# A change to a kernel

A Trainium2 kernel in raw Bass. Each change is traced through the code before it is run; then its result is given, and at the end why.

## The inputs

The reference program's inputs, by name, type and shape:

~~~text
x: float32 [128, 128, 384]
adj: float32 [128, 128, 128]
L0_gnn_Wl: float32 [2, 384, 384]
L0_gnn_bl: float32 [2, 384]
L0_gnn_Ws: float32 [2, 384, 384]
L0_gnn_bs: float32 [2, 384]
L0_gnn_Wr: float32 [2, 384, 384]
L0_gnn_br: float32 [2, 384]
L0_gnn_ln_w: float32 [2, 384]
L0_gnn_ln_b: float32 [2, 384]
L0_ffn_enc_w: float32 [384, 64]
L0_ffn_enc_b: float32 [64]
L0_ffn_sw_w: float32 [64, 8]
L0_ffn_sw_b: float32 [8]
L0_ffn_w1: float32 [8, 384, 64]
L0_ffn_b1: float32 [8, 64]
L0_ffn_w2: float32 [8, 64, 384]
L0_ffn_b2: float32 [8, 384]
~~~

## The kernel

This version passes the check below. Parts that the changes do not touch are left out, as marked.

~~~python
from contextlib import ExitStack
import numpy as np
import concourse.bass as bass
from concourse import mybir
F32 = mybir.dt.float32
F32R = mybir.dt.float32r
I32 = mybir.dt.int32
U32 = mybir.dt.uint32
ALU = mybir.AluOpType
ACT = mybir.ActivationFunctionType
AX_X = mybir.AxisListType.X
P = 128
# ... lines 13 to 18 left out
def build(nc, x, adj, Wl, bl, Ws, bs, Wr, br, ln_w, ln_b,
          enc_w, enc_b, sw_w, sw_b, w1, b1, w2, b2, out):
    B, S, D = x.shape
    L = Wl.shape[0]
    C = D // P
    E, _, R = w1.shape
    TOKENS = B * S
# ... lines 26 to 32 left out
    BATCH = 4
    RING = 8
    FRONT, ROUNDER = TILE, float(1 << 23)
    assert S == P and D == C * P and C == 3 and L == 2 and 2 * R == P and B % RING == 0 and CAP % P == 0
# ... lines 37 to 39 left out
    with ctx:
# ... lines 41 to 47 left out
        bank = [ctx.enter_context(nc.psum_tensor(f"bank{k}", [P, 512], F32)) for k in range(8)]
# ... lines 49 to 70 left out
        ends_done, tiles_ready = sem("ends_done"), sem("tiles_ready")
        gnn_ctx = ExitStack()
        with gnn_ctx:
# ... lines 74 to 108 left out
            rows = sb("rows", [P, RING, WORDS], F32, gnn_ctx)
# ... lines 110 to 125 left out
            ones = sb("ones", [P, P], F32, gnn_ctx)
            earlier = sb("earlier", [P, P], F32, gnn_ctx)
# ... lines 128 to 138 left out
            one_hot = sb("one_hot", [P, BATCH, E], F32, gnn_ctx)
            counts = ring_sb(2, "counts", [P, BATCH + 1, E])
# ... lines 141 to 146 left out
            for name, shape in (("bases", [P, E]), ("held", [P, E]), ("rough", [P, E]), ("rounded", [P, E]),
                                ("tiles_of", [P, E]), ("lower", [P, E, E]), ("lower_tiles", [P, E, E]),
                                ("tiles_upto", [P, E]), ("behind", [P, E]), ("skipped", [P, E]), ("skip", [P, 1]),
                                ("expert", [P, 1]), ("expert_at_most", [P, 1]), ("experts", [P, E + 1]),
                                ("ends", [P, E + 1]), ("own_end", [P, E + 1]), ("end", [P, 1]), ("number", [P, 1]),
                                ("straight", [P, 1]), ("twice", [P, 1]), ("twice_wide", [P, P]), ("position", [P, T]), ("in_expert", [P, 1]), ("in_buckets", [P, 1]), ("row", [P, 1])):
                per_tile[name] = sb(f"per_tile_{name}", shape, F32, gnn_ctx)
            x_loaded = [sem(f"x_loaded{k}") for k in range(2)]
            xres_loaded = sem("xres_loaded")
            adj_loaded = [sem(f"adj_loaded{k}") for k in range(ADJS)]
            x1_bn_done, x1_stats_done, x1_eps_added, x1_rstd_done, x1_scale_ready = map(sem, (
                "x1_bn_done", "x1_stats_done", "x1_eps_added", "x1_rstd_done", "x1_scale_ready"))
            x1T_done, x1T_copied, logits_done, rows_taken, logits_turned, logits_read = map(sem, (
                "x1T_done", "x1T_copied", "logits_done", "rows_taken", "logits_turned", "logits_read"))
            picks_built = sem("picks_built")
            neg_ready, lowest_done, below_ready, odds_ready, odds_sum_done, prob_ready = map(sem, (
                "neg_ready", "lowest_done", "below_ready", "odds_ready", "odds_sum_done", "prob_ready"))
            key_done, best_done, one_hot_ready = map(sem, ("key_done", "best_done", "one_hot_ready"))
            carried, first_added, second_added, third_added, counts_ready = map(sem, (
                "carried", "first_added", "second_added", "third_added", "counts_ready"))
            places_done, placed_done, dest_done, ids_done, ids_moved, dest_ready = map(sem, (
                "places_done", "placed_done", "dest_done", "ids_done", "ids_moved", "dest_ready"))
            table, table_done, table_turned = map(sem, ("table", "table_done", "table_turned"))
            bias_loaded = sem("bias_loaded")
            ln1_bn_done, ln1_stats_done = sem("ln1_bn_done"), sem("ln1_stats_done")
            ln1_eps_added, ln1_rstd_done, ln1_scale_ready = sem("ln1_eps_added"), sem("ln1_rstd_done"), sem("ln1_scale_ready")
            h0_ready = sem("h0_ready")
            hT_done, hThi_ready, hTlo_ready = map(sem, ("hT_done", "hThi_ready", "hTlo_ready"))
            own_done, max_done, negmax_ready, exp_done = map(sem, ("own_done", "max_done", "negmax_ready", "exp_done"))
            delta_ready, own_ready, deltaT_done, deltaThi_ready, deltaTlo_ready = map(sem, (
                "delta_ready", "own_ready", "deltaT_done", "deltaThi_ready", "deltaTlo_ready"))
            uphi_ready, downhi_ready, uplo_ready, downlo_ready = map(sem, (
                "uphi_ready", "downhi_ready", "uplo_ready", "downlo_ready"))
            denom_done, denomsq_done = map(sem, ("denom_done", "denomsq_done"))
            opened = sem("opened")
            selfseed_ready, leftseed_ready, rightseed_ready = map(sem, ("selfseed_ready", "leftseed_ready", "rightseed_ready"))
            left_done, right_done, ctx_done = map(sem, ("left_done", "right_done", "ctx_done"))
            seed_cleared = sem("seed_cleared")
            selfterm_ready, lefthi_ready, leftlo_ready, righthi_ready, rightlo_ready = map(sem, (
                "selfterm_ready", "lefthi_ready", "leftlo_ready", "righthi_ready", "rightlo_ready"))
            bn_done, stats_done, eps_added, scale_ready, centred, tail_done, relu_done = map(sem, (
                "bn_done", "stats_done", "eps_added", "scale_ready", "centred", "tail_done", "relu_done"))
            x1_ready = sem("x1_ready")
            hT_bank, turned_bank, score_bank = bank[0], bank[1], bank[7]
            left_bank, right_bank, own_bank = bank[2], bank[3], bank[4]
            ctx_banks = (bank[5], bank[6])
            setup_bank = bank[1]
            EXPO, TURNED = slice(P, 2 * P), slice(0, P)
            SLOT = (slice(0, P), slice(P + D, P + D + P))
            WINDOW = (slice(0, P + D), slice(P, P + D + P))
            SCORES = (slice(0, P), slice(D, P + D))
            SELF = (slice(P, P + D), slice(0, D))
            TURNED_X1, TURNED_X1_LAST = slice(2 * P, 4 * P), slice(3 * P, 4 * P)
            PART = P // BATCH
# ... lines 201 to 207 stand in the diff
            route_parts = setup_bank[:, C * P:C * P + (C + 1) * E]
            weight_banks = (bank[4], bank[5], bank[6])
            LAG = 2
            UNITS = L * B
            FIRST, LAST = LAG + 1 + 3 * RING, B - 2 - ADJS
            assert RING % ADJS == 0 and FIRST % 2 == 1
            TURN_LAG, LOGIT_LAG, CHOICE_LAG, PLACE_LAG, SCATTER_LAG = LAG + 2, LAG + 3, LAG + 4, LAG + 5, LAG + 6
            def place(s, l):
                if l == 0:
                    return s if isinstance(s, int) and s < LAG else s * 2 - LAG
                return s + B if isinstance(s, int) and s + LAG >= B else s * 2 + (LAG + 1)
            def known(s, l, key):
                return None if isinstance(s, int) and not 0 <= s < B else (s, l, key)
            def around(i, key, half):
                if half == 0:
                    return (known(i, 0, key), known(i - 1 - LAG, 1, key - 1 - LAG) or known(i - 1, 0, key - 1),
                            known(i - LAG, 1, key - LAG) or known(i + 1, 0, key + 1))
                return (known(i - LAG, 1, key - LAG), known(i, 0, key) or known(i - 1 - LAG, 1, key - 1 - LAG),
                        known(i + 1, 0, key + 1) or known(i + 1 - LAG, 1, key + 1 - LAG))
            def second(i, key, half):
                if isinstance(i, int) and i < LAG:
                    return known(i + 1 - LAG, 1, key + 1 - LAG) or known(i + 2, 0, key + 2)
                if half == 0:
                    return known(i + 1, 0, key + 1) or known(i + 1 - LAG, 1, key + 1 - LAG)
                return (known(i + 1 - LAG, 1, key + 1 - LAG) if known(i + 1, 0, key + 1)
                        else known(i + 2 - LAG, 1, key + 2 - LAG))
            def slots(i, key):
                for half in range(2):
                    u, w, v = around(i, key, half)
                    if u or (isinstance(i, int) and i == B + LAG and half == 0):
                        yield half, u, w, v, second(i, key, half) if u else None
                    else:
                        yield half, None, None, None, None
            def number(u, half):
                n = place(u[0], u[1])
                return n, n % 2 if isinstance(n, int) else half
            def later(n):
                return not isinstance(n, int) or n > 0
            def steps(eng, step):
                for i in range(0, B + SCATTER_LAG):
                    step(i, i)
            def sample(i, key, lag):
                return None if isinstance(i, int) and not 0 <= i - lag < B else (i - lag, (key - lag) % RING)
            def batch_end(i, key, lag):
                s = sample(i, key, lag)
                return s if s and s[1] % BATCH == BATCH - 1 else None
            def leaving(i, key, half):
                for back in range(2):
                    end = batch_end(i, key, SCATTER_LAG + back)
                    if end and isinstance(end[0], int) and end[0] == B - 1:
# ... lines 258 to 261 left out
            def passed(i):
                return min(UNITS, UNITS - (B + LAG - i)) if isinstance(i, int) and i >= B else 0
# ... lines 264 to 278 left out
            with nc.Block() as block:
# ... lines 280 to 339 left out
                def _(pe):
                    def turn_h(v, n):
# ... lines 342 to 349 left out
                        for c in range(C):
                            last = pe.transpose(hT_bank[:, c * P:(c + 1) * P], rows[:, c * P:(c + 1) * P], ident[:])
                        last.then_inc(hT_done, 1)
                    def project(o, l, m, k):
                        for c in range(C):
                            hi, lo = own_hi[:, l, c, SLOT[k]], own_lo[:, l, c, SLOT[k]]
                            pe.matmul(o, hi, w_hi(l, m, c), start=False, stop=False, skip_group_check=True)
                            pe.matmul(o, hi, w_lo(l, m, c), start=False, stop=False, skip_group_check=True)
                            last = pe.matmul(o, lo, w_hi(l, m, c), start=False, stop=(c == C - 1), skip_group_check=True)
                        return last
                    def own_products(u, n, k):
# ... lines 361 to 364 left out
                        for c in range(C):
                            hi, lo = own_hi[:, l, c, SLOT[k]], own_lo[:, l, c, SLOT[k]]
                            own_w_hi, own_w_lo = own_hi[:, l, c, WINDOW[k]], own_lo[:, l, c, WINDOW[k]]
                            pe.matmul(own_bank[:], hi, own_w_hi, start=False, stop=False, skip_group_check=True)
                            pe.matmul(own_bank[:], hi, own_w_lo, start=False, stop=False, skip_group_check=True)
                            last = pe.matmul(own_bank[:], lo, own_w_hi, start=False, stop=(c == C - 1), skip_group_check=True)
                        last.then_inc(own_done, 1)
                    def project_left(u, n, k):
                        pe.wait_ge(leftseed_ready, n + 1)
                        project(left_bank[:, 0:D], u[1], 0, k).then_inc(left_done, 1)
# ... lines 375 to 384 left out
                    def aggregate(n, k):
                        o = ctx_banks[k][:, 0:D]
                        pe.wait_ge(selfterm_ready, n + 1)
                        pe.wait_ge(leftlo_ready, n + 1)
                        up_hi, up_lo = deltaT_hi[:, 0:P], deltaT_lo[:, 0:P]
                        down_hi, down_lo = deltaT_hi[:, P:2 * P], deltaT_lo[:, P:2 * P]
                        pe.wait_ge(uphi_ready, n + 1)
                        pe.matmul(o, up_hi, left_hi[:], start=False, stop=False, skip_group_check=True)
                        pe.matmul(o, up_hi, left_lo[:], start=False, stop=False, skip_group_check=True)
                        pe.wait_ge(rightlo_ready, n + 1)
                        pe.wait_ge(downhi_ready, n + 1)
                        pe.matmul(o, down_hi, right_hi[:], start=False, stop=False, skip_group_check=True)
                        pe.matmul(o, down_hi, right_lo[:], start=False, stop=False, skip_group_check=True)
                        pe.wait_ge(uplo_ready, n + 1)
                        pe.matmul(o, up_lo, left_hi[:], start=False, stop=False, skip_group_check=True)
                        pe.wait_ge(downlo_ready, n + 1)
                        pe.matmul(o, down_lo, right_hi[:], start=False, stop=True, skip_group_check=True
                                  ).then_inc(ctx_done, 1)
                    def turn_x1_first(s, k, n):
                        pe.wait_ge(x1_ready, s + 1)
                        pe.wait_ge(deltaTlo_ready, n)
                        if later(s):
                            pe.wait_ge(x1T_copied, s)
                        for c in range(2):
                            pe.transpose(turned_bank[:, (2 + c) * P:(3 + c) * P], rows[:, k, c * P:(c + 1) * P], ident[:])
                    def turn_x1_last(s, k, n):
                        pe.wait_ge(hThi_ready, n)
                        if after(s, 1) and k % BATCH == 0:
                            pe.wait_ge(rows_taken, s)
                        pe.transpose(hT_bank[:, TURNED_X1_LAST], rows[:, k, 2 * P:3 * P], ident[:]).then_inc(x1T_done, 1)
                    def score_bank_free(n, u):
                        if u or n == UNITS:
                            pe.wait_ge(delta_ready, n + 1 if u else n)
                        else:
                            pe.wait_ge(exp_done, n + 1)
                    def logits(s, k, n):
                        pe.wait_ge(route_made, 1)
                        pe.wait_ge(hThi_ready, n)
                        for c in range(C):
                            for t in range(BATCH):
                                last = pe.matmul(logit_rows_of[t * PART:(t + 1) * PART, :], route_w[:, c, :],
                                                 x1T[:, t, c * P:(c + 1) * P],
                                                 start=(c == 0), stop=(c == C - 1), skip_group_check=True)
                        last.then_inc(logits_done, BATCH)
                    def turn_logits(s, k, n):
                        pe.wait_ge(rows_taken, s + 1)
                        pe.wait_ge(picks_built, 2)
                        pe.wait_ge(deltaTlo_ready, n)
                        if after(s, 1):
                            pe.wait_ge(logits_read, s + 1 - BATCH)
                        pe.matmul(logits_of, logit_rows[:], row_picks[:].rearrange("p t e -> p (t e)"),
# ... lines 436 to 443 stand in the diff
                        pe.matmul(places_of, earlier[:], one_hot[:].rearrange("p t e -> p (t e)"), start=True, stop=False)
                        pe.matmul(places_of, ones[:], side[:, 0:BATCH, :].rearrange("p t e -> p (t e)"),
                                  start=False, stop=True).then_inc(places_done, BATCH)
                    def make_router():
                        pe.wait_ge(const_in, 16 * CONST_LOADS)
                        for c in range(C):
                            last = pe.transpose(setup_bank[0:R, c * P:(c + 1) * P], enc_in[:, c, :], ident[:])
                        last.then_inc(encT_done, 1)
                        pe.wait_ge(encT_made, 1)
                        pe.wait_ge(encb_made, 1)
                        for c in range(C):
                            pe.matmul(route_parts[:, c * E:(c + 1) * E], encT[:, c, :], sw_in[:], start=True, stop=True)
                        pe.matmul(route_parts[:, C * E:(C + 1) * E], encb_wide[:], sw_in[:],
                                  start=True, stop=True).then_inc(route_done, 1)
                    def turn_weights(l):
                        pe.wait_ge(wt_in[l], 16 * 3)
                        for m in range(3):
                            for dc in range(C):
                                n = (l * 3 + m) * C + dc
                                if n >= 3:
                                    pe.wait_ge(wT_lo_made, n - 2)
                                for oc in range(C):
                                    last = pe.transpose(weight_banks[n % 3][:, oc * P:(oc + 1) * P],
                                                        stage[:, m, l, oc, dc * P:(dc + 1) * P], ident[:])
                                last.then_inc(wT_done, 1)
                    def open_banks():
                        pe.wait_ge(wT_lo_made, 3 * C * L)
                        pe.wait_ge(wT_hi_made, 3 * C * L)
                        pe.wait_ge(ident_r_made, 1)
                        for b in (left_bank, right_bank, own_bank, *ctx_banks):
                            pe.matmul(b[:, 0:D], ident_r[:], wT_hi[:, 0, 0, 0, :], start=True, stop=True)
                        pe.matmul(own_bank[:, D:D + P], ident_r[:], wT_hi[:, 0, 0, 0, 0:P], start=False, stop=True,
                                  skip_group_check=True).then_inc(opened, 1)
                    def step(i, key):
                        for half, u, _, v, t in slots(i, key):
                            n = passed(i)
                            if u:
                                n, odd = number(u, half)
                                project_left(u, n, odd)
                                project_right(u, n, odd)
                            turning = half == 1 and sample(i, key, TURN_LAG)
                            routed = half == 0 and sample(i, key, LOGIT_LAG)
                            counted = half == 1 and batch_end(i, key, PLACE_LAG)
                            scored = half == 1 and batch_end(i, key, LOGIT_LAG)
                            if routed:
# ... lines 489 to 498 stand in the diff
                                turn_delta(n)
                            if turning:
                                turn_x1_last(*turning, n + 2 if t else UNITS)
                            if t:
                                turn_h(t, n + 2)
                            if v:
                                own_products(v, n + 1, 1 - odd)
                            if u:
                                aggregate(n, odd)
                            if u and isinstance(i, int) and i == 0:
                                make_router()
                    assert C == 3
                    pe.wait_ge(ident_made, 1)
                    turn_h((0, 0, 0), 0)
                    for l in range(L):
                        turn_weights(l)
                    open_banks()
# ... lines 516 to 525 stand in the diff
                                 ).then_inc(table_turned, 1)
                    pe.wait_ge(table_done, 3)
                    pe.matmul(twice_of, per_tile["twice_wide"][0:TILES, :], ident[0:TILES, 0:TILES], start=True, stop=True
                              ).then_inc(table_turned, 1)
                @block.scalar
                def _(act):
                    def exponentials(n, odd):
                        act.wait_ge(negmax_ready, n + 1)
                        if later(n):
                            act.wait_ge(delta_ready, n)
                        act.activation(score_bank[:, EXPO], own_bank[:, SCORES[odd]], ACT.Exp, bias=neg_max[odd][:, 0:1],
                                       scale=float(D) ** -0.5, accum_out=exp_sum[odd][:, 0:1]).then_inc(exp_done, 1)
                    def seed_left(u, n):
                        if later(n):
                            act.wait_ge(leftlo_ready, n)
                            act.wait_ge(lefthi_ready, n)
                        act.copy(left_bank[:, 0:D], bias_rep[0][:, u[1], :]).then_inc(leftseed_ready, 1)
                    def seed_right(u, n):
                        if later(n):
                            act.wait_ge(rightlo_ready, n)
                            act.wait_ge(righthi_ready, n)
                        act.copy(right_bank[:, 0:D], bias_rep[1][:, u[1], :]).then_inc(rightseed_ready, 1)
                    def seed_own(u, n, k):
                        if later(n):
                            act.wait_ge(exp_done, n)
                            act.wait_ge(selfterm_ready, n)
                        else:
                            act.wait_ge(seed_cleared, 2)
                        act.copy(own_bank[:], own_seed[:, u[1], WINDOW[k]]).then_inc(selfseed_ready, 1)
                    def self_term(n, odd):
                        act.wait_ge(own_done, n + 1)
                        act.wait_ge(own_ready, n + 1)
                        if not isinstance(n, int) or n > 1:
                            act.wait_ge(tail_done, n - 1)
                        act.activation(ctx_banks[odd][:, 0:D], own_bank[:, SELF[odd]], ACT.Copy,
                                       scale=sum_own[odd][:, 0:1]).then_inc(selfterm_ready, 1)
                    def normalise_x(s, k):
                        act.wait_ge(ln1_scale_ready, s + 1)
                        if later(s):
                            act.wait_ge(hT_done, place(s - 1, 0) + 1)
                        act.activation(h0[:], x_in[k][:], ACT.Identity, bias=ln1_shift[:, 0:1],
                                       scale=ln1_scale[:, 0:1]).then_inc(h0_ready, 1)
                    def high_left(n):
                        act.wait_ge(left_done, n + 1)
                        if later(n):
                            act.wait_ge(ctx_done, n)
                        act.copy(left_hi[:], left_bank[:, 0:D]).then_inc(lefthi_ready, 1)
                    def high_right(n):
                        act.wait_ge(right_done, n + 1)
# ... lines 575 to 683 left out
                def _(dve):
# ... lines 685 to 701 left out
                    def masked_sums(u, n, odd):
# ... lines 703 to 710 left out
                        dve.tensor_tensor_reduce(delta[:], score_bank[:, EXPO], adj_in[key % ADJS][:], 1.0, 0.0,
# ... lines 712 to 748 left out
                    def low_left(n):
                        dve.wait_ge(lefthi_ready, n + 1)
                        dve.tensor_tensor(left_lo[:], left_bank[:, 0:D], left_hi[:].bitcast(F32), ALU.subtract
# ... lines 752 to 775 left out
                    def x1_stats(s, k):
# ... lines 777 to 781 left out
                        if later(s):
                            dve.wait_ge(x1_scale_ready, s)
                        dve.nop(nofuse=True)
                        dve.bn_aggr(x1_mv[:], x1_bn[:]).then_inc(x1_stats_done, 1)
                    def read_logits(s, k):
# ... lines 787 to 791 left out
                        dve.tensor_tensor(neg_logits[:], logits_of.rearrange("p (t e) -> p t e", e=E),
                                          rows[:, first:first + BATCH, SCALE].unsqueeze(2).broadcast_to([P, BATCH, E]),
                                          ALU.mult).then_inc(logits_read, BATCH)
                        dve.wait_ge(logits_read, s + 1)
                        dve.tensor_tensor(neg_logits[:], neg_logits[:],
                                          route_nb[:].unsqueeze(1).broadcast_to([P, BATCH, E]), ALU.add
                                          ).then_inc(neg_ready, BATCH)
                    def compare_logits(s):
# ... lines 800 to 805 left out
                        dve.tensor_tensor(below[:], neg_logits[:], lowest[:].unsqueeze(2).broadcast_to([P, BATCH, E]),
                                          ALU.subtract).then_inc(below_ready, BATCH)
                    def weigh(s, k):
# ... lines 809 to 812 left out
                        if after(s, 1):
                            dve.wait_ge(one_hot_ready, s + 1 - BATCH)
                        dve.scalar_tensor_tensor(key_of[:], below[:], 0.0,
                                                 rank[:].unsqueeze(1).broadcast_to([P, BATCH, E]),
# ... lines 817 to 819 left out
                    def choose(s):
# ... lines 821 to 823 left out
                        if after(s, 1):
                            dve.wait_ge(dest_done, s + 1 - BATCH)
                            dve.wait_ge(counts_ready, s + 1 - BATCH)
                        dve.tensor_tensor(one_hot[:], key_of[:], best[:].unsqueeze(2).broadcast_to([P, BATCH, E]),
                                          ALU.is_equal).then_inc(one_hot_ready, BATCH)
                    def read_places(s):
                        dve.wait_ge(places_done, s + 1)
                        if after(s, 1):
                            dve.wait_ge(dest_done, s + 1 - BATCH)
                        dve.tensor_tensor(placed[:], places_of.rearrange("p (t e) -> p t e", e=E), one_hot[:], ALU.mult
                                          ).then_inc(placed_done, BATCH)
# ... lines 835 to 842 left out
                    def destinations(s, k):
                        first = k - (BATCH - 1)
                        dve.wait_ge(ids_done, s + 1)
                        dve.wait_ge(placed_done, s + 1)
# ... lines 847 to 861 left out
                    def tile_table():
                        o = {name: t[0:TILES] for name, t in per_tile.items()}
                        dve.wait_ge(ends_done, 1)
                        dve.wait_ge(route_consts_made, 1)
                        dve.tensor_tensor(o["held"], ends_of[0:TILES, :], o["bases"], ALU.subtract).then_inc(table, 1)
                        dve.tensor_copy(o["ends"][:, 0:E], ends_of[0:TILES, :]).then_inc(table, 1)
# ... lines 868 to 875 left out
                        dve.tensor_tensor(o["lower_tiles"], o["lower"],
                                          o["tiles_of"].unsqueeze(1).broadcast_to([TILES, E, E]), ALU.mult
# ... lines 878 to 881 left out
                        dve.tensor_scalar(o["behind"], o["tiles_upto"], o["number"][:, 0:1], None, ALU.is_le
                                          ).then_inc(table, 1)
                        dve.wait_ge(table, 8)
                        dve.tensor_reduce(o["expert"], o["behind"], AX_X, ALU.add).then_inc(table, 1)
                        dve.tensor_tensor_reduce(o["skipped"], o["behind"], o["tiles_of"], 1.0, 0.0, ALU.mult, ALU.add,
# ... lines 887 to 913 left out
                        dve.tensor_scalar(o["twice_wide"], ones[0:TILES, :], o["twice"][:, 0:1], None, ALU.mult
# ... lines 915 to 919 left out
                    def constants():
# ... lines 921 to 928 left out
                        dve.memset(ones[:], 1.0).then_inc(filled, 1)
                        for e in range(E):
                            dve.memset(counts[1][:, BATCH, e:e + 1], float((e * CAP + FRONT) // P)).then_inc(filled, 1)
# ... lines 932 to 951 left out
                    def step(i, key):
                        for half, u, w, v, _ in slots(i, key):
# ... lines 954 to 957 left out
                            chosen = half == 1 and batch_end(i, key, CHOICE_LAG)
# ... lines 959 to 1000 left out
                            if chosen:
                                choose(chosen[0])
# ... lines 1003 to 1014 left out
                    def first_steps(i, key):
                        step(i, key)
                        if isinstance(i, int) and i == 0:
                            dve.wait_ge(filled, 1)
                            dve.wait_ge(const_in, 16 * CONST_LOADS)
                            dve.tensor_scalar(encb_wide[:], ones[0:R, :], encb_col[:, 0:1], None, ALU.mult
                                              ).then_inc(encb_made, 1)
                            centre_encoder()
                            router()
                    steps(dve, first_steps)
                    tile_table()
                @block.gpsimd
                def _(pool):
                    def split_hT(n, odd, l):
                        pool.wait_ge(hThi_ready, n + 1)
                        if not isinstance(n, int) or n > 1:
                            pool.wait_ge(right_done, n - 1)
                        pool.tensor_tensor(own_lo[:, l, :, SLOT[odd]], hT[:].rearrange("p (c t) -> p c t", c=C),
                                           own_hi[:, l, :, SLOT[odd]].bitcast(F32), ALU.subtract).then_inc(hTlo_ready, 1)
                    def x1_scale(s, k):
                        pool.wait_ge(x1_stats_done, s + 1)
                        if later(s):
                            pool.wait_ge(x1_rstd_done, s)
                        pool.nop(nofuse=True)
                        pool.tensor_scalar(x1_t[:], x1_mv[:, 1:2], LN_INPUT_EPS, None, ALU.add).then_inc(x1_eps_added, 1)
                        pool.wait_ge(x1_eps_added, s + 1)
                        pool.tensor_tensor(rows[:, k, SCALE:SCALE + 1], x1_t[:], minus_half[:, 0:1], ALU.pow
                                           ).then_inc(x1_rstd_done, 1)
                        pool.wait_ge(x1_rstd_done, s + 1)
                        pool.nop(nofuse=True)
                        pool.tensor_scalar(rows[:, k, SHIFT:SHIFT + 1], x1_mv[:, 0:1], rows[:, k, SCALE:SCALE + 1], -1.0,
                                           ALU.mult, ALU.mult).then_inc(x1_scale_ready, 1)
                    def count(s, k):
                        now = counts[k // BATCH]
                        carry = counts[1 - k // BATCH][:, BATCH, :]
                        pool.wait_ge(one_hot_ready, s + 1)
                        if after(s, 1):
                            pool.wait_ge(counts_ready, s + 1 - BATCH)
                        else:
                            pool.wait_ge(filled, 1 + E)
                        if after(s, 2):
                            pool.wait_ge(places_done, s + 1 - 2 * BATCH)
                        pool.tensor_copy(now[:, 0, :], carry).then_inc(carried, BATCH)
                        pool.tensor_tensor(now[:, 1:5, :], one_hot[:], carry.unsqueeze(1).broadcast_to([P, BATCH, E]),
                                           ALU.add).then_inc(first_added, BATCH)
                        pool.wait_ge(first_added, s + 1)
                        pool.tensor_tensor(now[:, 2:5, :], now[:, 2:5, :], one_hot[:, 0:3, :], ALU.add
                                           ).then_inc(second_added, BATCH)
                        pool.wait_ge(second_added, s + 1)
                        pool.tensor_tensor(now[:, 3:5, :], now[:, 3:5, :], one_hot[:, 0:2, :], ALU.add
                                           ).then_inc(third_added, BATCH)
                        pool.wait_ge(third_added, s + 1)
                        pool.tensor_tensor(now[:, 4:5, :], now[:, 4:5, :], one_hot[:, 0:1, :], ALU.add
# ... lines 1068 to 1073 stand in the diff
                            rows[:, slot, :], None
                        ).then_inc(scattered[slot], 16)
                    def cut_high(n):
                        pool.wait_ge(deltaThi_ready, n + 1)
                        if later(n):
                            pool.wait_ge(ctx_done, n)
                        pool.nop(nofuse=True)
                        pool.affine_select(out=deltaT_hi[:, 0:P], in_=turned_hi[:], compare_op=ALU.is_gt, fill=0.0,
                                           base=0, pattern=[[-1, P]], channel_multiplier=1).then_inc(uphi_ready, 1)
                        pool.affine_select(out=deltaT_hi[:, P:2 * P], in_=turned_hi[:], compare_op=ALU.is_gt, fill=0.0,
                                           base=0, pattern=[[1, P]], channel_multiplier=-1).then_inc(downhi_ready, 1)
                    def cut_low(n):
                        pool.wait_ge(deltaTlo_ready, n + 1)
                        pool.nop(nofuse=True)
                        pool.affine_select(out=deltaT_lo[:, 0:P], in_=turned_lo[:], compare_op=ALU.is_gt, fill=0.0,
                                           base=0, pattern=[[-1, P]], channel_multiplier=1).then_inc(uplo_ready, 1)
                        pool.affine_select(out=deltaT_lo[:, P:2 * P], in_=turned_lo[:], compare_op=ALU.is_gt, fill=0.0,
                                           base=0, pattern=[[1, P]], channel_multiplier=-1).then_inc(downlo_ready, 1)
                    def square_denominator(n, odd):
                        pool.wait_ge(denom_done, n + 1)
                        if not isinstance(n, int) or n > 1:
                            pool.wait_ge(eps_added, n - 1)
                        pool.nop(nofuse=True)
                        pool.tensor_scalar(denom_sq[odd][:], denom[odd][:], denom[odd][:, 0:1], LN_LAYER_EPS,
                                           ALU.mult, ALU.mult).then_inc(denomsq_done, 1)
                    def layer_scale(n, odd):
                        pool.wait_ge(stats_done, n + 1)
                        pool.wait_ge(denomsq_done, n + 1)
                        pool.tensor_tensor(var_e[odd][:], mv[odd][:, 1:2], denom_sq[odd][:], ALU.add
                                           ).then_inc(eps_added, 1)
                        pool.wait_ge(eps_added, n + 1)
                        if not isinstance(n, int) or n > 1:
                            pool.wait_ge(tail_done, n - 1)
                        pool.tensor_tensor(out_scale[odd][:], var_e[odd][:], minus_half[:, 0:1], ALU.pow
                                           ).then_inc(scale_ready, 1)
                    def x_scale(s):
                        pool.wait_ge(ln1_stats_done, s + 1)
                        if later(s):
                            pool.wait_ge(h0_ready, s)
                        pool.nop(nofuse=True)
                        pool.tensor_scalar(ln1_t[:], ln1_mv[:, 1:2], LN_INPUT_EPS, None, ALU.add
                                           ).then_inc(ln1_eps_added, 1)
                        pool.wait_ge(ln1_eps_added, s + 1)
                        pool.tensor_tensor(ln1_scale[:], ln1_t[:], minus_half[:, 0:1], ALU.pow
                                           ).then_inc(ln1_rstd_done, 1)
                        pool.wait_ge(ln1_rstd_done, s + 1)
                        pool.nop(nofuse=True)
                        pool.tensor_scalar(ln1_shift[:], ln1_mv[:, 0:1], ln1_scale[:, 0:1], -1.0,
                                           ALU.mult, ALU.mult).then_inc(ln1_scale_ready, 1)
                    def step(i, key):
                        for half, u, w, _, t in slots(i, key):
                            if half == 0 and isinstance(i, int) and i < LAG:
                                x_scale(i + 2)
                            if w:
                                layer_scale(*number(w, 1 - half))
                            if u:
                                n, odd = number(u, half)
# ... lines 1131 to 1137 stand in the diff
                            if u:
                                cut_high(n)
                                cut_low(n)
                            if half == 0 and known(i + 2, 0, key + 2) and not (isinstance(i, int) and i < LAG):
                                x_scale(i + 2)
                            if measured:
                                x1_scale(*measured)
                            if t:
                                split_hT(n + 2, odd, t[1])
                    pool.memset(minus_half[:], -0.5)
                    pool.memset(ident[:], 0.0).then_inc(zeroed, 1)
                    pool.wait_ge(zeroed, 1)
                    pool.nop(nofuse=True)
                    pool.affine_select(out=ident[:], in_=ident[:], compare_op=ALU.not_equal, fill=1.0,
                                       base=0, pattern=[[-1, P]], channel_multiplier=1).then_inc(ident_made, 1)
                    x_scale(0)
                    split_hT(0, 0, 0)
                    x_scale(1)
                    split_hT(1, 1, 0)
                    for e in range(E):
                        pool.memset(rank[:, e:e + 1], float(E - e))
                    pool.memset(row_picks[:], 0.0).then_inc(picks_built, 1)
                    pool.wait_ge(picks_built, 1)
                    pool.nop(nofuse=True)
                    pool.affine_select(out=row_picks[:], in_=row_picks[:], compare_op=ALU.not_equal, fill=1.0,
                                       base=0, pattern=[[-PART, BATCH], [-1, E]], channel_multiplier=1
                                       ).then_inc(picks_built, 1)
                    pool.wait_ge(filled, 1)
                    pool.affine_select(out=earlier[:], in_=ones[:], compare_op=ALU.is_gt, fill=0.0,
                                       base=0, pattern=[[1, P]], channel_multiplier=-1)
                    pool.iota(ids[:], pattern=[[P, BATCH]], base=0, channel_multiplier=1,
                              allow_small_or_imprecise_dtypes=True).then_inc(ids_made, 1)
                    pool.wait_ge(pads_cleared, 1)
                    pool.iota(pads[:].bitcast(I32)[:, :, ID], pattern=[[1, T]], base=TOKENS, channel_multiplier=T
                              ).then_inc(pads_made, 1)
                    for name, pattern, base, by_partition in (
                            ("bases", [[CAP, E]], FRONT, 0), ("experts", [[1, E + 1]], 0, 0), ("number", [[1, 1]], 0, 1),
                            ("straight", [[1, 1]], FRONT, TILE), ("lower", [[1, E], [-1, E]], 0, 0), ("position", [[1, T]], 0, T)):
                        pool.iota(per_tile[name][:], pattern=pattern, base=base, channel_multiplier=by_partition,
                                  allow_small_or_imprecise_dtypes=True).then_inc(row_consts, 1)
                    pool.wait_ge(row_consts, 6)
                    pool.nop(nofuse=True)
                    pool.tensor_scalar(per_tile["lower"][:], per_tile["lower"][:], 0.0, None, ALU.is_ge
                                       ).then_inc(route_consts_made, 1)
                    steps(pool, step)
        ffn_ctx = ExitStack()
        with ffn_ctx:
            def ring_sb(n, name, shape, dt=F32):
# ... lines 1186 to 1222 left out
            with nc.Block() as block:
                @block.sync
                def _(sp):
# ... lines 1226 to 1233 left out
                    for k in range(RING):
                        sp.wait_ge(scattered[k], 16 * (B // RING))
# ... lines 1236 to 1242 left out
                def _(pe):
                    def turn(j, k):
# ... lines 1245 to 1250 left out
                        for c in range(C):
                            o = first[:, c * TILE:(c + 1) * TILE] if c < 2 else last_bank[:, 0:TILE]
                            for t in range(T):
                                last = pe.transpose(o[:, t * P:(t + 1) * P],
                                                    n2_rows[k % 2][:, t, c * P:(c + 1) * P], ident[:])
                        last.then_inc(turned, 1)
                    def hidden(j, k):
# ... lines 1258 to 1263 left out
                        for c in range(C):
                            last = pe.matmul(o, w1_pick[k % 2][:, c, :, :].rearrange("p h r -> p (h r)"),
                                             n2T[k % 2][:, c, :], start=(c == 0), stop=(c == C - 1))
                        last.then_inc(hidden_done, 1)
# ... lines 1268 to 1290 left out
                def _(act):
# ... lines 1292 to 1298 left out
                    def pick_w1(j, k):
# ... lines 1300 to 1302 left out
                        act.copy(w1_pick[k % 2][:], w1_all[:, e, :, :].unsqueeze(2).broadcast_to([P, C, 2, R])
# ... lines 1304 to 1431 left out
~~~

## The check

Each version is built for the chip and then run in the instruction-level simulator with its race detector on. The run must end, and the outputs must be finite and agree with the reference within bounds. A version can fail by a data race, a semaphore race, a deadlock, NaN or inf, wrong values, a read of memory that it has not written, or a refusal by the build. The simulator fills memory that was never written with NaN and refuses most reads of bytes that still belong to an earlier tile. The race detector takes semaphore waits and drains, with what follows from them, as order. Queue order serves between TensorE's matmuls and transposes, except in the row-tile case below; on another engine it does not order a compute instruction's write after an earlier compute instruction's read, whatever the distance. It also counts as data races, when nothing orders them, two engines on one PSUM bank and 32-partition quadrant, reads included; two matmuls from different row tiles of one tiling mode into one bank and quadrant; and two Pool instructions in which different Q7 cores both read or both write the same 16 partitions, the cores being counted from each operand's start partition. A wait on an engine's compute instruction covers its earlier compute instructions. Most reads of SBUF or PSUM bytes last written under another tensor's name are refused, padding included.

## Change 1, to the kernel above

~~~diff
--- before.py
+++ after.py
@@ -201,7 +201,7 @@
             logit_rows_of = hT_bank[:, TURNED_X1_LAST]
             logits_of = turned_bank[:, P:P + BATCH * E]
             places_of = score_bank[:, 2 * P + BATCH * E:2 * P + 2 * BATCH * E]
-            ends_of = score_bank[:, 2 * P + 2 * BATCH * E:2 * P + 2 * BATCH * E + E]
+            ends_of = left_bank[:, 0:E]
             rows_of = score_bank[0:1, 2 * P + 3 * BATCH * E:2 * P + 3 * BATCH * E + TILES]
             experts_of = score_bank[0:1, 2 * P + 3 * BATCH * E + TILES:2 * P + 3 * BATCH * E + 2 * TILES]
             twice_of = hT_bank[:, 0:TILES]
@@ -436,8 +436,27 @@
                                   start=True, stop=True).then_inc(logits_turned, BATCH)
                     def places(s, k, n, u):
                         score_bank_free(n, u)
+                        pe.wait_ge(one_hot_ready, s + 1)
+                        if s == B - 1:
+                            pe.wait_ge(counts_ready, s + 1 - BATCH)
+                            pe.wait_ge(placed_done, s + 1 - BATCH)
+                            carry = counts[1 - k // BATCH][:, BATCH, :]
+                            pe.matmul(places_of, earlier[:], one_hot[:].rearrange("p t e -> p (t e)"),
+                                      start=True, stop=False, skip_group_check=True)
+                            pe.matmul(places_of.rearrange("p (t e) -> p t e", e=E), ones[:],
+                                      carry.unsqueeze(1).broadcast_to([P, BATCH, E]),
+                                      start=False, stop=False, skip_group_check=True)
+                            for behind in range(1, BATCH):
+                                last = pe.matmul(places_of[:, behind * E:BATCH * E], ones[:],
+                                                 one_hot[:, 0:BATCH - behind, :].rearrange("p t e -> p (t e)"),
+                                                 start=False, stop=(behind == BATCH - 1), skip_group_check=True)
+                            last.then_inc(places_done, BATCH)
+                            pe.matmul(ends_of, ones[:], carry, start=True, stop=False)
+                            for t in range(BATCH):
+                                last = pe.matmul(ends_of, ones[:], one_hot[:, t, :], start=False, stop=(t == BATCH - 1))
+                            last.then_inc(ends_done, 1)
+                            return
                         pe.wait_ge(counts_ready, s + 1)
-                        pe.wait_ge(one_hot_ready, s + 1)
                         if after(s, 1):
                             pe.wait_ge(placed_done, s + 1 - BATCH)
                         side = counts[k // BATCH]
@@ -489,10 +508,10 @@
                                 pe.wait_ge(x1T_copied, routed[0] + 1)
                                 if routed[1] % BATCH == BATCH - 1:
                                     logits(*routed, n + 2 if t else UNITS)
+                            if turning:
+                                turn_x1_first(*turning, n)
                             if counted:
                                 places(*counted, n, u)
-                            if turning:
-                                turn_x1_first(*turning, n)
                             if scored:
                                 turn_logits(*scored, n)
                             if u:
@@ -516,10 +535,6 @@
                     turn_h((1, 0, 1), 1)
                     own_products((0, 0, 0), 0, 0)
                     steps(pe, step)
-                    pe.wait_ge(counts_ready, B)
-                    pe.wait_ge(placed_done, B)
-                    pe.matmul(ends_of, ones[:], counts[(B // BATCH - 1) % 2][:, BATCH, :], start=True, stop=True
-                              ).then_inc(ends_done, 1)
                     pe.wait_ge(table_done, 2)
                     pe.transpose(rows_of, per_tile["row"][0:TILES, :], ident[0:TILES, 0:TILES])
                     pe.transpose(experts_of, per_tile["expert_at_most"][0:TILES, :], ident[0:TILES, 0:TILES]
@@ -1068,6 +1083,8 @@
                                            ).then_inc(counts_ready, BATCH)
                     def scatter(s, slot):
                         pool.wait_ge(dest_ready, s + 1)
+                        if s == B - 1:
+                            pool.wait_ge(x1_scale_ready, B)
                         pool.nop(nofuse=True)
                         pool.indirect_dma_start(
                             buckets, bass.IndirectOffsetOnAxis(ap=dest_words[:, slot:slot + 1].bitcast(U32), axis=0),
@@ -1131,7 +1148,7 @@
                                 square_denominator(n, odd)
                             measured = half == 1 and sample(i, key, TURN_LAG)
                             chosen = half == 0 and batch_end(i, key, PLACE_LAG)
-                            if chosen:
+                            if chosen and chosen[0] != B - 1:
                                 count(*chosen)
                             for s, k, slot in leaving(i, key, half):
                                 scatter(s, slot)
~~~

### Trace

1. The diff, hunk by hunk.
 - `ends_of` moves from score_bank (bank 7) to `left_bank[:, 0:E]` (bank 2).
 - `places` gains a branch for s == B-1: five matmuls into `places_of`, then five into `ends_of`, with `places_done` and `ends_done`. The `one_hot_ready` wait moves up.
 - In PE `step`, `turn_x1_first` moves before `places`.
 - The PE tail loses waits `counts_ready` B and `placed_done` B, and the ends matmul.
 - Pool `scatter` gains a wait on `x1_scale_ready` B for s == B-1.
 - Pool `count` is skipped for the last batch.

2. Values. For s = B-1, k = 7, so `carry = counts[0][:, BATCH, :]`. `count` of batch end B-5 (k = 3) wrote `now = counts[0]`, whose slice 4 is carry plus all four one_hots, ending with `counts_ready` B-4. The branch waits for exactly s+1-BATCH = B-4. The old `now[:, t]` was carry + one_hot[0..t-1]. The new loop adds `one_hot[:, 0:BATCH-behind]` at columns from `behind*E`: t=1 gets oh0; t=2 gets oh1 (behind 1) and oh0 (behind 2); t=3 gets oh2, oh1, oh0. Carry goes to all four. The `earlier` term is unchanged. The ends sum is carry + oh0..oh3, equal to the old `now[:, 4]`. All are integers in fp32, so the results match.

3. Accumulation bits. The first places matmul has `start=True` over all BATCH*E columns, which clears bank 7's bits and sets those columns' bits. The later four have `start=False` on a subset, so they add. The first ends matmul clears bank 2 and the next four add to the same columns. No other group is open between them. This agrees with the `first_mm` rule on the Trainium skill's page "PSUM — Partial Sum Buffer".

4. Operands. `carry.unsqueeze(1).broadcast_to([P, BATCH, E])` is an SBUF moving operand with a zero step in a free dim; the output is the same [P, BATCH, E] shape over contiguous columns. Partitions come from dim 0 in both. The other operands are contiguous fp32 slices. Everything stays within one bank, and K and M are 128, so no row tiles differ. No printed rule refuses a repeated moving source; the Trainium skill does not say more. The groups with differing regions carry `skip_group_check=True`; the ends group uses one identical region throughout, with one start and one stop.

5. Is left_bank free at the new write? places(B-1) runs at i = B-1+7 = B+6. The last unit is (B-1, 1), at i = B+1, half 1, n = UNITS-1. Its `aggregate` makes PE wait `leftlo_ready` UNITS; `low_left` reads the bank after `lefthi_ready`, which follows ACT's `high_left`, which follows `left_done`, which follows the seed. So PE has ordered every DVE and ACT access of bank 2 before i = B+6. The suffix of `low_left` is left out, but `seed_left` uses the same semaphore as release of the bank. No later unit exists to seed it again.

6. Reads of `ends_of` come in `tile_table` after `ends_done` 1, set by the last ends matmul. DVE may run `read_places` on bank 7 while PE writes bank 2: different banks, so no conflict. That would have been one with the old address.

7. Bank 7 in the new branch: `score_bank_free` gets n = passed(B+6) = UNITS and no u, so it waits `delta_ready` UNITS. The old places were read under `placed_done` B-4, which the branch waits for. `one_hot_ready` B covers the choice. `earlier`, written on Pool before any count, is covered by the `counts_ready` wait; `ones` precedes the chain through `filled`.

8. Removed tail waits. `rows_of` and `experts_of` are transposed into bank 7 after `table_done` 2. Does the last `read_places` race with them? `table_done` is counted from `tile_table`, behind all DVE steps, and a wait on a DVE instruction covers earlier ones. The increments themselves are left out, but rows come from the table's own result, so they follow `ends_done` work on DVE. Ordered.

9. Who still needs `counts_ready` above B-4? `choose(B-1)` waits s+1-BATCH = B-4; `count` is not called; non-last places wait at most B-4. In printed code nothing waits for B. PE's removed tail read of counts[1] has no remaining reader.

10. Moved `turn_x1_first`. At step i it handles s = i-4, places handles i-7, so both occur when s ≡ 2 mod 4. Deadlock would need `x1_ready(s)` to need this step's places. x1's slot held s-8, of batch end s-7, whose places ran at step s and whose scatters fall at s+1 and s+2. This step is s+4, so no cycle. `x1T_copied` s was already met in half 0 by the `routed` wait.

11. Did places' waits protect turned_bank from `read_logits`? With batch end e, turn_logits is at e+5, choose at e+6 half 1, and the moved transpose at e+7 half 1. In steady state, PE's `aggregate` in e+7 half 0 waits `leftlo_ready` from a DVE instruction issued in step e+7, behind choose and hence `read_logits`. For the drain case e = B-5, i = B+2 has no u; PE then relies on aggregate(UNITS-1) of step B+1 half 1, on x1_ready B-1, and on the copy of x1T. Where exactly `read_logits` stands in DVE's step is left out; if it comes at B+1 half 0 or earlier, the `leftlo_ready` UNITS wait covers it. The turn at B+1 half 1 (sample B-3), which did not move, itself already needs protection from that read. A small doubt remains here.

12. Scatter. Skipping `count` removes Pool's self waits that saw x1_scale results land. x1_scale(s+1) waits `x1_eps_added`, later in Pool's queue than x1_scale(s)'s last write, so samples up to B-2 are covered. For B-1 the added `x1_scale_ready` B closes it; x1_scale(B-1) is at i = B+3, before the scatter at B+7 or later, so no hang. For s = 0..B-5 count still runs.

13. WAR on Pool/DVE: one_hot of the last batch is never rewritten, and counts[1] is not written again. PE's longer reading of them races with nothing.

14. Weighing: values, banks, bits and semaphore totals all hold. The riskiest new access is the ends write to bank 2, closed by `pe.wait_ge(leftlo_ready, n + 1)` in `aggregate`. The residual risks are the moved transpose in the drain against an unseen `read_logits` position, and the build's view of the broadcast operand. The version is expected to pass.

Verdict before the run: it passes the check (chance of passing: 82 in 100).

### Result

The version passed the check. It also gave the right result on a Trainium2 chip.

## Why change 1 passed

A near version failed with a data race:

~~~text
RaceCondition: Single-core race (core 0)
READ(rows) without proper synchronization with prior op WRITE(rows) which is Pool instruction #3121, but this READ is only synchronized with Pool instructions through #3120. The current op is SDMA packets on SWDGE queue 0 (qPoolDynamic) engines 0,1,2,3,4,5,6,7,8,9,10,11,12,13,14,15 (#127 on engine 0).
[cut]
~~~

From that version to this one:

~~~diff
--- before.py
+++ after.py
@@ -1084,4 +1084,6 @@
                     def scatter(s, slot):
                         pool.wait_ge(dest_ready, s + 1)
+                        if s == B - 1:
+                            pool.wait_ge(x1_scale_ready, B)
                         pool.nop(nofuse=True)
                         pool.indirect_dma_start(
~~~

The easiest break was the last scatter. `x1_scale` makes Pool write SCALE and SHIFT into `rows`, and its last write, SHIFT, increments `x1_scale_ready`. For sample B-1 this happens at i = B+3. In the old kernel Pool then ran `count` for the last batch at i = B+6, and waits such as `pool.wait_ge(first_added, s + 1)` on its later instructions also covered that SHIFT write.

`if chosen and chosen[0] != B - 1:` drops that count. Samples up to B-2 stay covered by the next `x1_scale`'s wait on `x1_eps_added`; sample B-1 has no successor. `pool.wait_ge(x1_scale_ready, B)` replaces the lost order.

The near version lacks only that guard and wait. Its message has an SDMA packet reading `rows`, synchronised with Pool through #3120, while the write is #3121. These are likely the SCALE write, waited for through `x1_rstd_done`, and the SHIFT write of sample B-1; the message names no source line.

The deciding rule comes from the message: for the race detector, issuing the DMA from Pool's own queue gives no order after Pool's earlier compute. The Trainium skill's GPSIMD page says of Pool instructions that completion gates whatever waits on the instruction's semaphore and does not hold back the next Pool instruction. The near version on a chip: not run.

The trace in hindsight. The forecast was right. Step 12 decided it: it found that skipping `count` removes Pool's self waits, that samples up to B-2 are covered, and that the added wait closes B-1. The near version's race confirms this. Step 13 names the wrong buffer: the new branch reads `counts[0]`, as step 2 says, not `counts[1]`; `counts[0]` is not written again either, so its conclusion holds. 

The pass settles, for the simulator, step 4's doubt about the broadcast operand in the build and step 11's doubt about the moved transpose in the drain. Step 11 rested on the unseen places of `read_logits` and `low_left` in DVE's step. Step 8 rested on the unseen increments of `table_done`, and step 5 partly on the unseen suffix of `low_left`. Step 14 called the bank 2 write the riskiest access; the near version points to the scatter.

To carry over. When a change skips a block on one engine, list the earlier writes of that engine which the block's own waits covered, and check that the last trip's DMA read of those bytes still has a wait or an explicit drain that covers their final write.
